# A change to a kernel

A Trainium2 kernel in raw Bass. Each change is traced through the code before it is run; then its result is given, and at the end why.

## The inputs

From the reference program:

~~~python
kernel_name = 'mk_conv_attn_hybrid_d2_conv_nchw128_f0c822'
~~~

The reference program's inputs, by name, type and shape:

~~~text
x: float32 [8, 128, 48, 48]
L0_conv_Wq: float32 [128, 128]
L0_conv_bq: float32 [128]
L0_conv_Wk: float32 [128, 128]
L0_conv_bk: float32 [128]
L0_conv_Wv: float32 [128, 128]
L0_conv_bv: float32 [128]
L0_conv_se_w1: float32 [8, 128]
L0_conv_se_w2: float32 [128, 8]
L0_conv_gamma: float32 [1]
L1_ffn_router_w: float32 [128, 8]
L1_ffn_router_b: float32 [8]
L1_ffn_expert_w: float32 [8, 128, 128]
L1_ffn_expert_b: float32 [8, 128]
~~~

## The kernel

This version passes the check below. Parts that the changes do not touch are left out, as marked.

~~~python
import concourse.bass as bass
from concourse import mybir
from contextlib import ExitStack
F32 = mybir.dt.float32
F32R = mybir.dt.float32r
ALU = mybir.AluOpType
ACT = mybir.ActivationFunctionType
AX = mybir.AxisListType
B, C, NTOK = 8, 128, 48 * 48
E, RED = 8, 8
TILE = 128
NT = NTOK // TILE
BW = 3 * TILE
NB = NTOK // BW
TPB = BW // TILE
LW = 2 * BW
TPS = LW // 128
LB = NTOK // LW
CHUNK = 512
QC = [(a, min(CHUNK, NTOK - a)) for a in range(0, NTOK, CHUNK)]
EC = [(0, CHUNK), (CHUNK, 3 * CHUNK), (4 * CHUNK, NTOK - 4 * CHUNK)]
GN_EPS, LN_EPS = 1e-5, 1e-5
SHIFT = C / 2.0
LAG = 2
LAG0 = 3
PTS = 6
RING0 = 6
ROW_BUFFER = {(0, 0): 1, (0, 1): 0, (1, 0): 3, (1, 1): 2, (2, 0): 4, (2, 1): 4}
def piece_of(j):
    return next(u for u, (a, w) in enumerate(EC) if a <= j * TILE < a + w)
EARLIER_BLOCK = {1: {8: [('uln',)], 10: [('uapply',)], 13: [('ut',)], 16: [('router',)]}, 2: {1: [('gates',)]},
                 3: {6: [('expert', 0)], 9: [('scaled', 0)], 12: [('expert', 1)], 13: [('scaled', 1)]},
                 4: {4: [('expert', 2)], 9: [('scaled', 2)]}}
BASE_TILES = {(1, 9): [0], (2, 6): [1], (3, 6): [2], (4, 6): [3], (5, 6): [4], (5, 14): [5]}
IMAGE = {(4, 17): [('stat', 0)], (5, 4): [('stat', 1)], (5, 10): [('stat', 2), ('stat', 3)], (5, 12): [('stat', 4)], (6,
# ... lines 36 to 38 left out
def values(b, n, j):
    of = {0: (n - 2, [NT - 2]), 1: (n - 2, [NT - 1]), 2: (n - 2, []), NT - 1: (n - 1, [j - LAG0, j - LAG0 + 1])}
    m, tiles = of.get(j, (n - 1, [j - LAG0]))
    if m < 0:
        return []
    return [("pv", b, m, t) for t in tiles] + ([("oevac", b, m)] if NT - 1 in tiles else [])
# ... lines 45 to 84 left out
def statistics(b):
    return [("stat", b, m) for m in range(NB)] + [("gn_mean", b), ("gn_dev", b), ("gn_var", b), ("gn_norm", b),
                                                  ("se_in", b), ("se_out", b)]
def moe(b, m, norm, ut, router, experts):
    s = {router: [("router", b, m)], router + 1: [("gates", b, m)]}
    if ut is not None:
        merge(s, {ut: [("ut", b, m)]})
    if norm is not None:
        merge(s, {norm: [("uln", b, m)], norm + 1: [("uapply", b, m)]})
    for i, slot in enumerate(experts):
        s.setdefault(slot, []).append((("expert", "scaled")[i % 2], b, m, i // 2))
    return s
MOE_SLOTS = [(6, 9, 11, [13, 13, 15, 16, 17, 18]), (22, 25, 26, [28, 28, 31, 31, 32, 33]), (31, 34, 35,
             [37, 38, 39, 40, 41, 42]), (39, 42, 43, [45, 45, 46, 46, 47, 47]), (44, 48, 49, [50, 51, 51, 52, 52, 54])]
O1_SLOTS = [20, 29, 38, 40]
LAST_O1_SLOTS = [20, 23, 38, 40, 48, 56]
LAST_MOE_SLOTS = [(6, 9, 11, [13, 13, 15, 16, 17, 18]), (21, 24, 25, [26, 26, 28, 29, 30, 31]), (27, 32, 33,
                  [34, 35, 36, 37, 37, 39]), (39, 41, 42, [43, 43, 44, 44, 45, 45]), (43, 46, 47,
                  [48, 48, 49, 49, 50, 50]), (48, 51, 52, [57, 57, 58, 60, 60, 62]), (56, 59, 61,
                  [63, 63, 64, 64, 65, 65])]
PROJECT_SLOTS = {0: [('xg', 0)], 2: [('xg', 1)], 4: [('xg', 2)], 10: [('qproj', 0), ('vproj', 0)], 12: [('vproj', 1)],
                 18: [('vproj', 2)], 19: [('vproj', 3), ('qproj', 1)], 20: [('vproj', 4), ('vproj', 5)]}
EARLY_SLOTS = [([12, 14, 15, 16, 17], 17, [20, 21, 23]), ([21, 21, 23, 23, 24], 25, [25, 26, 29]), ([25, 26, 27, 27, 30], 31,
               [32, 34, 37])]
def one_block(b, w):
    return b + 1 == B and w >= (LB - 1) * NT
def source(b, w):
    if TPS <= w < 2 * TPS:
        return w - TPS, 0
    if NT + 2 * TPS <= w < NT + 3 * TPS and b + 1 < B:
        return w - NT - 2 * TPS, 1
    return None
def mirrored(b, w):
    if NT <= w < NT + TPS:
        return w - NT, 0
    if 2 * NT + TPS <= w < 2 * NT + 2 * TPS and b + 1 < B:
        return w - 2 * NT - TPS, 1
    return None
def slot_kind(b, w):
    return "m1" if mirrored(b, w) else "s1"
def early(b):
    s = {}
    for r, (banks, top, exps) in enumerate(EARLY_SLOTS):
        for c, slot in enumerate(banks):
            merge(s, {slot: [("score", b, 0, r, c)]})
        merge(s, {top: [("row_max", b, 0, r)]})
        for u, slot in enumerate(exps):
            merge(s, {slot: [("exp", b, 0, r, u)]})
    return s
def merge(slots, more):
    for slot, steps in more.items():
        slots.setdefault(slot, []).extend(steps)
SOON = ("expert", "scaled", "vproj", "qproj", "score", "row_max", "gates")
FIRST_BLOCK = {0: [('fold', 0)], 1: [('fold', 1)], 4: [('fold', 2), ('foldsplit',)]}
def first_stage():
    s = statistics(0)[:9]
    s.insert(s.index(("gn_mean", 0)) + 1, ("fuse", 0))
    s += [("xgnorm", 0, 0), ("xg", 0, 0), ("xgnorm", 0, 1), ("qproj", 0, 0), ("vproj", 0, 0), ("xg", 0, 1), ("xgnorm", 0, 2),
          ("score", 0, 0, 0, 0), ("xg", 0, 2), ("score", 0, 0, 0, 1), ("score", 0, 0, 0, 2), ("score", 0, 0, 0, 3),
          ("score", 0, 0, 0, 4), ("row_max", 0, 0, 0), ("exp", 0, 0, 0, 0)]
    rest = {8: [("gn_norm", 0)], 10: [("se_in", 0)], 13: [("se_out", 0)], 14: [("spread", 0)]}
    merge(rest, {j: [("vproj", 0, m)] for j, m in {6: 1, 7: 2, 8: 3, 10: 4, 12: 5}.items()})
    return s + [step for j in range(len(QC), NT)
                for step in (attention0(0, 0, j) if j > len(QC) else []) + rest.get(j, [])]
# ... lines 149 to 157 left out
    for m, slot in enumerate(LAST_O1_SLOTS if b + 1 == B else O1_SLOTS):
# ... lines 159 to 189 left out
PLAN = first_stage() + [step for b in range(B) for step in batch(b)]
RAISES = {
# ... lines 192 to 209 left out
    "router": ["ring_full", "logit_max_ready"], "gates": ["gate_exp_ready", "gates_ready"],
    "expert": ["ring_full", "expert_added"], "scaled": ["ring_full", "terms_ready", "terms_paired", "tile_added"],
}
LAST = {"score": "score_ready", "s1": "p1_exp_ready", "o1evac": "o1_chan_ready", "o1half": "o1_chan_ready", "fold": "bias_left", "gn_dev": "gn_dev_ready", "gn_var": "gn_var_ready", "se_in": "se_hidden_ready", "se_out": "se_exp_ready",
        "fuse": "fused_ready", "vproj": "v_lo_ready", "rows": "base_rows_ready",
        "qproj": "q_lo_ready", "pt": "pt_lo_ready", "ot": "o_added", "tnt": "tnt_lo_ready", "o1t": "o1_added",
        "ut": "u_lo_ready", "router": "logit_max_ready", "expert": "expert_added", "scaled": "terms_ready"}
CHAINED = {"stat": 1, "gn_dev": 2, "se_out": 6, "rowsum": 3, "ot": 2, "ln": 6, "o1add": 5, "uln": 6, "router": 8, "gates": 3,
           "expert": 3, "lnapply": 2, "uapply": 2}
LAST_BLOCK, LAST_TILE = (B - 1, NB - 1), ("scaled", B - 1, NB - 1, TPB - 1)
def linked(step):
    return 4 if step == LAST_TILE else CHAINED.get(step[0], 0)
def count():
    order, links, total = {name: {} for names in RAISES.values() for name in names}, {}, 0
    for step in PLAN:
        for name in RAISES[step[0]]:
            order[name][step] = len(order[name]) + 1
        links[step] = total
        total += linked(step)
    return order, links
ORDER, LINKS = count()
RING = list(ORDER["ring_full"])
def ring_order(left):
    order = [0, 1, 2, 3, 4, RING0, RING0 + 1]
    turn = -left % len(order)
    return order[turn:] + order[:turn]
def ring_banks():
    free = [RING0, RING0 + 1, 0, 1, 2, 3, 4]
    had, bank, before = {}, {}, {}
    ring_index = {step: i for i, step in enumerate(RING)}
    ordered = -1
    for step in PLAN:
        kind, b = step[0], step[1]
# ... lines 243 to 256 left out
        if step in ORDER["ring_full"]:
# ... lines 258 to 262 left out
RING_BANK, BANK_BEFORE = ring_banks()
def build(nc, x, tokens, wqkv, channel, se, ew, eb, y):
    ctx = ExitStack()
    with ctx:
        def sb(name, shape, dt=F32):
            return ctx.enter_context(nc.sbuf_tensor(name, shape, dt))
        ps = ctx.enter_context(nc.psum_tensor("ps", [128, 8, 512], F32))
# ... lines 270 to 284 left out
        rw_pair = sb("rw_pair", [128, 2, E], F32R)
        ew_hi = sb("ew_hi", [128, E * 128], F32R)
        ew_lo = sb("ew_lo", [128, E * 128], F32R)
        x_chan = sb("x_chan", [128, NTOK])
        t_tok = sb("t_tok", [128, NT, 128])
        rows_src = sb("rows_src", [128, 2, 128])
# ... lines 291 to 310 left out
        acc = sb("acc", [128, 2, TPB, 128])
        o_chan = sb("o_chan", [128, BW])
        p_rows = row_space[:, 0:5 * NTOK].rearrange("p (s w) -> p s w", s=5)
        terms = p_rows[:, 2, LW:LW + 2 * 5 * 128].rearrange("p (s a w) -> p s a w", s=2, a=5)
        keep = sb("keep", [128, TPS - 1, LW])
# ... lines 316 to 322 left out
        FOLD = E * 128 + E
        fold_w = t_tok[:, 0:9, :].rearrange("p t w -> p (t w)")[:, 0:FOLD]
        fold_b = t_tok[:, 9:18, :].rearrange("p t w -> p (t w)")[:, 0:FOLD]
        ew_stage, rw_stage = fold_w[:, 0:E * 128], fold_w[:, E * 128:FOLD]
# ... lines 327 to 345 left out
        logits = sb("logits", [128, TPB, E])
# ... lines 347 to 353 left out
        gates = sb("gates", [128, 2, TPB, E])
        def signal(name):
            return ctx.enter_context(nc.semaphore(name))
        gn_stats_ready = signal("gn_stats_ready")
        ring_full = signal("ring_full")
# ... lines 359 to 364 left out
        xg_norm_ready = signal("xg_norm_ready")
# ... lines 366 to 378 left out
        q_lo_ready = signal("q_lo_ready")
# ... lines 380 to 383 left out
        pt_lo_ready = signal("pt_lo_ready")
        pv_done = signal("pv_done")
        o_chan_ready = signal("o_chan_ready")
        o_added = signal("o_added")
# ... lines 388 to 400 left out
        o1_added = signal("o1_added")
# ... lines 402 to 405 left out
        u_lo_ready = signal("u_lo_ready")
        logit_max_ready = signal("logit_max_ready")
        gate_exp_ready = signal("gate_exp_ready")
        gates_ready = signal("gates_ready")
        expert_added = signal("expert_added")
        terms_ready = signal("terms_ready")
        terms_paired = signal("terms_paired")
        tile_added = signal("tile_added")
# ... lines 414 to 421 left out
        e_hi_ready = signal("e_hi_ready")
        e_split = signal("e_split")
        w_hi_ready = signal("w_hi_ready")
        w_lo_ready = signal("w_lo_ready")
        vector_chain = signal("vector_chain")
        y_stored = [signal(f"y_stored{i}") for i in range(2)]
        signals = {s.name: s for s in (score_ready, p1_exp_ready, o1_chan_ready, base_rows_ready, fused_ready, bias_left, expert_added, terms_ready, gn_dev_ready, gn_var_ready,
                                       logit_max_ready, o_added, o1_added, pt_lo_ready, q_lo_ready,
# ... lines 430 to 432 left out
        FOLD_PARTS = [(0, 512), (512, 1024), (1024, FOLD)]
        def at(sem, *step):
            return ORDER[sem.name][step]
        def ring_bank(step):
            return ps[:, RING_BANK[step], :]
        def row_part(n, r, a, w):
            if r == TPB - 1 and n % 2 and a >= EC[-1][0]:
                return row_space[:, 5 * NTOK + a - EC[-1][0]:5 * NTOK + a - EC[-1][0] + w]
            return p_rows[:, ROW_BUFFER[r, n % 2], a:a + w]
        def with_bias(step):
            return ring_bank(step)[:, 0:TPB * 130].rearrange("p (t w) -> p t w", w=130)
        def kept(t, which):
            if t < TPS - 1:
                return keep[:, t, :]
            return t_late[:, :, :].rearrange("p t w -> p (t w)") if which else p_rows[:, ROW_BUFFER[2, 0], 0:LW]
        def exponentials(b, w):
            return kept(*source(b, w)) if source(b, w) else p1_f[:, w % 2, :]
        def filled(step):
            return at(ring_full, *step)
        def chained(step, links):
            return LINKS[step] + links
        def term_of(b, m, k, i):
            if ("scaled", b, m, k) == LAST_TILE:
                return keep[:, 0, i * 128:(i + 1) * 128]
            if m == 4:
                slot = k if b + 1 == B else k % 2
                return x_chan[:, (slot * 5 + i) * 128:(slot * 5 + i + 1) * 128]
            return terms[:, (m + k) % 2, i, :]
        def residual(m, k):
            return t_tok[:, TPB * m + k, :] if m < 4 else t_late[:, TPB * (m - 4) + k, :]
        def tile_before(b, m, k, distance):
            if ("scaled", b, m, k) == LAST_TILE:
                return None
            if (b, m) == (B - 1, 4):
                distance = 3
            t = (b * NB + m) * TPB + k - distance
            return (t // (NB * TPB), t // TPB % NB, t % TPB) if t >= 0 else None
        def u_high(b, m):
            return q_hi[:, 0, :] if (b, m) == LAST_BLOCK else u_hi[:, :]
        def u_low(b, m):
            return q_lo[:, 0, :] if (b, m) == LAST_BLOCK else u_lo[:, :]
        def tiled(ap):
            return ap.rearrange("p (t w) -> p t w", w=128)
        @block.sync
        def _(sp):
            def load(b, u):
                cols = slice(u * LW, (u + 1) * LW)
                sp.dma_start(x_chan[:, cols], x[b][:, cols]).then_inc(x_loaded[u], 16)
# ... lines 481 to 483 left out
            load(0, 2)
            sp.dma_start(biases[:, 0:4], channel).then_inc(biases_loaded, 16)
            sp.dma_start(se_sb[:, :], se).then_inc(se_loaded, 16)
            sp.dma_start(fold_b, eb).then_inc(fold_loaded, 16)
            sp.dma_start(fold_w, ew).then_inc(fold_loaded, 16)
            def load_tokens(b, u):
                tiles = slice(0, 4 * TPB) if u == 0 else slice(4 * TPB, NT)
                sp.dma_start(t_tok[:, tiles, :], tokens[b][:, tiles, :]).then_inc(tokens_loaded[u], 16)
            sp.wait_ge(e_split, 2)
            load_tokens(0, 0)
            load_tokens(0, 1)
            def store(b, mb):
                sp.wait_ge(tile_added, at(tile_added, "scaled", b, mb, TPB - 1))
                sp.dma_start(y[b, mb], acc[:, mb % 2, :, :]).then_inc(y_stored[mb % 2], 16)
            for b in range(B):
                if b + 1 < B:
                    sp.wait_ge(xg_norm_ready, at(xg_norm_ready, "xgnorm", b, LB - 1))
                    if b:
                        sp.wait_ge(tile_added, at(tile_added, "scaled", b - 1, 4, TPB - 1))
                    for u in range(LB):
                        load(b + 1, u)
# ... lines 505 to 519 left out
        def _(pool):
# ... lines 521 to 538 left out
            def take(step):
                kind, b = step[0], step[1]
                if kind == "gn_var":
                    pool.wait_ge(gn_var_ready, at(gn_var_ready, *step))
                    pool.tensor_tensor(grstd, gve, minus_half[:, 0:1], ALU.pow).then_inc(gn_rstd_ready, 1)
                if kind == "baset":
                    m = step[2]
                    t = t_tok[:, TPB * m:TPB * (m + 1), :]
                    shape = [128, TPB, 128]
                    pool.wait_ge(base_rows_ready, at(base_rows_ready, "rows", b, 0))
                    pool.wait_ge(tokens_loaded[m // 4], 16 * (b + 1))
                    pool.tensor_tensor(t, t, base_rows[:, 0, :].unsqueeze(1).broadcast_to(shape), ALU.mult)\
                        .then_inc(base_scaled, 1)
                    pool.wait_ge(base_scaled, at(base_scaled, *step))
                    pool.tensor_tensor(t, t, base_rows[:, 1, :].unsqueeze(1).broadcast_to(shape), ALU.add)\
                        .then_inc(base_tok_ready, 1)
                if kind == "ln":
                    pool.wait_ge(ln_var_ready, at(ln_var_ready, *step))
                    pool.tensor_tensor(ln_rs[:, :], ln_ve[:, :], minus_half[:, :], ALU.pow).then_inc(ln_rstd_ready, 1)
                if kind == "scaled" and step != LAST_TILE:
                    m, k = step[2:]
                    term = [term_of(b, m, k, i) for i in range(5)]
                    total, paired = acc[:, m % 2, k, :], at(terms_paired, *step) * 4 - 4
                    pool.wait_ge(terms_ready, at(terms_ready, *step))
                    pool.tensor_tensor(term[0], term[0], term[1], ALU.add).then_inc(terms_paired, 1)
                    pool.tensor_tensor(term[2], term[2], term[3], ALU.add).then_inc(terms_paired, 1)
                    pool.wait_ge(expert_added, at(expert_added, "expert", b, m, k))
                    pool.tensor_tensor(total, total, term[4], ALU.add).then_inc(terms_paired, 1)
                    pool.wait_ge(terms_paired, paired + 2)
                    pool.tensor_tensor(term[0], term[0], term[2], ALU.add).then_inc(terms_paired, 1)
                    pool.wait_ge(terms_paired, paired + 4)
                    pool.tensor_tensor(total, total, term[0], ALU.add).then_inc(tile_added, 1)
                if kind == "uln":
                    pool.wait_ge(u_var_ready, at(u_var_ready, *step))
                    pool.tensor_tensor(u_rs[:, :], u_ve[:, :], minus_half[:, :], ALU.pow).then_inc(u_rstd_ready, 1)
# ... lines 574 to 576 left out
        def _(act):
# ... lines 578 to 582 left out
            def take(step):
# ... lines 584 to 603 left out
                elif kind == "vproj":
                    m = step[2]
                    act.wait_ge(ring_full, filled(step))
                    if m == 0 and b:
                        act.wait_ge(pv_done, at(pv_done, "pv", b - 1, NB - 1, NT - 1))
                    act.activation(v_hi[:, TPB * m:TPB * (m + 1), :], with_bias(step)[:, :, 0:128], ACT.Copy)\
                        .then_inc(v_hi_ready, 1)
                elif kind == "foldsplit":
                    act.wait_ge(bias_folded, 1)
                    act.activation(rw_pair[:, 0, :], rw_stage, ACT.Copy).then_inc(e_hi_ready, 1)
                    act.activation(ew_hi[:, :], ew_stage, ACT.Copy).then_inc(e_hi_ready, 1)
                elif kind == "qproj":
                    n = step[2]
                    if not b and not n:
                        act.wait_ge(fused_ready, 3)
                    act.wait_ge(ring_full, filled(step))
                    act.activation(q_hi[:, n % 2, :], ring_bank(step)[:, 0:BW], ACT.Identity,
                                   bias=biases[:, 5:6]).then_inc(q_hi_ready, 1)
# ... lines 622 to 693 left out
                elif kind == "o1evac":
# ... lines 695 to 698 left out
                    act.activation(o1_chan[ib % 2].rearrange("p (s w) -> p s w", s=2), ps[:, 4:6, 0:BW],
                                   ACT.Copy).then_inc(o1_chan_ready, 1)
                elif kind == "ut":
                    act.wait_ge(ring_full, filled(step))
                    act.activation(u_high(b, step[2]), ring_bank(step)[:, 0:BW], ACT.Identity,
                                   bias=plus_one[:, :]).then_inc(u_hi_ready, 1)
                elif kind == "gates":
                    act.wait_ge(logit_max_ready, at(logit_max_ready, "router", *step[1:]))
                    act.activation(gexp[:, :, :], centred[:, :, :], ACT.Exp).then_inc(gate_exp_ready, 1)
                elif kind == "scaled":
                    m, k = step[2:]
                    act.wait_ge(ring_full, filled(step))
                    if k == 0:
                        act.wait_ge(gates_ready, at(gates_ready, "gates", b, m))
                    earlier = tile_before(b, m, k, 2)
                    if earlier:
                        act.wait_ge(tile_added, at(tile_added, "scaled", *earlier))
                    for e in range(E // 2):
                        ins = act.activation(term_of(b, m, k, e), ring_bank(step)[:, e * 128:(e + 1) * 128],
                                             ACT.Identity, scale=gates[:, m % 2, k, E // 2 + e:E // 2 + e + 1])
                    ins.then_inc(terms_ready, 1)
            for step in PLAN:
                take(step)
        @block.vector
        def _(dve):
            dve.wait_ge(consts_made, 11)
            def take(step):
                kind, b = step[0], step[1]
                links = [0]
                def link(ins):
                    links[0] += 1
                    ins.then_inc(vector_chain, 1)
# ... lines 731 to 752 left out
                elif kind == "foldsplit":
# ... lines 754 to 756 left out
                    dve.wait_ge(e_hi_ready, 2)
                    dve.tensor_tensor(rw_pair[:, 1, :], rw_stage, rw_pair[:, 0, :], ALU.subtract).then_inc(e_split, 1)
                    dve.tensor_tensor(ew_lo[:, :], ew_stage, ew_hi[:, :], ALU.subtract).then_inc(e_split, 1)
                elif kind == "gn_dev":
                    dve.wait_ge(gn_stats_ready, at(gn_stats_ready, "gn_mean", b))
                    dve.wait_ge(ring_full, filled(step))
                    bank = ring_bank(step)[:, 0:1]
                    link(dve.tensor_copy(gmean, bank))
# ... lines 765 to 847 left out
                        dve.wait_ge(tile_added, at(tile_added, "scaled", b - 1, 3, TPB - 1))
# ... lines 849 to 952 left out
                elif kind == "o1add":
# ... lines 954 to 962 left out
                    for k in range(TPB):
# ... lines 964 to 966 left out
                        if k < TPB - 1:
                            link(ins)
                    ins.then_inc(o1_added, 1)
                elif kind == "ut":
                    dve.wait_ge(u_hi_ready, at(u_hi_ready, *step))
                    dve.scalar_tensor_tensor(out=u_low(b, step[2]), in0=ring_bank(step)[:, 0:BW], scalar=1.0,
                                             in1=u_high(b, step[2]), op0=ALU.add, op1=ALU.subtract).then_inc(u_lo_ready, 1)
                elif kind == "router":
                    m = step[2]
                    dve.wait_ge(ring_full, filled(step))
                    shape = [128, TPB, E]
                    link(dve.tensor_reduce(logits[:, :, :],
                                           ring_bank(step)[:, 0:TPB * 2 * E].rearrange("p (t h e) -> p t e h", h=2,
                                                                                       e=E), AX.X, ALU.add))
                    dve.wait_ge(vector_chain, chained(step, links[0]))
                    link(dve.tensor_reduce(lmax[:, :], logits[:, :, :], AX.X, ALU.max))
                    dve.wait_ge(vector_chain, chained(step, links[0]))
                    dve.tensor_tensor(centred[:, :, :], logits[:, :, :],
                                      lmax[:, :].unsqueeze(2).broadcast_to(shape),
                                      ALU.subtract).then_inc(logit_max_ready, 1)
                    own = logits[:, :, :].unsqueeze(3).broadcast_to([128, TPB, E, E])
                    other = logits[:, :, :].unsqueeze(2).broadcast_to([128, TPB, E, E])
# ... lines 989 to 1013 left out
                elif kind == "expert":
                    m, k = step[2:]
                    dve.wait_ge(ring_full, filled(step))
                    if k == 0:
                        dve.wait_ge(gates_ready, at(gates_ready, "gates", b, m))
                        if b or m >= 2:
                            dve.wait_ge(y_stored[m % 2], 16 * (b * (NB // 2) + m // 2))
                    earlier = tile_before(b, m, k, 2)
                    if earlier:
                        dve.wait_ge(tile_added, at(tile_added, "scaled", *earlier))
                    sums = acc[:, m % 2, k, :], term_of(b, m, k, 4)
                    for e in range(E // 2):
                        term = ring_bank(step)[:, e * 128:(e + 1) * 128]
                        gate = gates[:, m % 2, k, e:e + 1]
                        if e >= 2:
                            dve.wait_ge(vector_chain, chained(step, links[0] - 1))
                        if e == 1:
                            ins = dve.tensor_scalar(sums[1], term, gate, None, ALU.mult)
# ... lines 1032 to 1035 left out
                        if e < E // 2 - 1:
                            link(ins)
                    ins.then_inc(expert_added, 1)
                elif step == LAST_TILE:
                    m, k = step[2:]
                    term = [term_of(b, m, k, i) for i in range(5)]
                    total = acc[:, m % 2, k, :]
                    dve.wait_ge(expert_added, at(expert_added, "expert", b, m, k))
                    link(dve.tensor_tensor(total, total, term[4], ALU.add))
                    dve.wait_ge(terms_ready, at(terms_ready, *step))
                    link(dve.tensor_tensor(term[0], term[0], term[1], ALU.add))
                    link(dve.tensor_tensor(term[2], term[2], term[3], ALU.add))
                    dve.wait_ge(vector_chain, chained(step, links[0]))
                    link(dve.tensor_tensor(term[0], term[0], term[2], ALU.add))
                    dve.wait_ge(vector_chain, chained(step, links[0]))
                    dve.tensor_tensor(total, total, term[0], ALU.add).then_inc(tile_added, 1)
                assert links[0] == linked(step), (kind, links[0])
            for step in PLAN:
                take(step)
        @block.tensor
        def _(pe):
            pe.wait_ge(consts_made, 11)
            def three(out, lhs_hi, lhs_lo, rhs_hi, rhs_lo, start=True, stop=True):
                pe.matmul(out, lhs_hi, rhs_hi, start=start, stop=False)
                pe.matmul(out, lhs_hi, rhs_lo, start=False, stop=False)
                return pe.matmul(out, lhs_lo, rhs_hi, start=False, stop=stop)
            def wait_ring(step):
                for earlier in BANK_BEFORE[step]:
                    kind, *rest = earlier
                    pe.wait_ge(signals[LAST[kind]], at(signals[LAST[kind]], {"o1t": "o1add"}.get(kind, kind), *rest))
            def wait_slot(b, w):
                if mirrored(b, w):
                    pe.wait_ge(p1_lo_ready, at(p1_lo_ready, "p1low", b, w))
                else:
                    pe.wait_ge(p1_exp_ready, at(p1_exp_ready, "s1", b, w))
            def transpose3(step, src):
                wait_ring(step)
                for k in range(TPB):
                    ins = pe.transpose(ring_bank(step)[:, k * 128:(k + 1) * 128], src(k), ident[:, :])
                ins.then_inc(ring_full, 1)
            def project(out, m):
                cols = slice(m * BW, (m + 1) * BW)
                return three(out, fused_hi[:, :], fused_lo[:, :], xg_hi[:, cols], xg_lo[:, cols])
            def take(step):
# ... lines 1080 to 1225 left out
                elif kind == "ut":
                    pe.wait_ge(u_tok_ready, at(u_tok_ready, "uapply", b, step[2]))
                    transpose3(step, lambda k: u_tok[:, k, :])
                elif kind == "router":
                    m = step[2]
                    if not b and not m:
                        pe.wait_ge(e_split, 2)
                    pe.wait_ge(u_lo_ready, at(u_lo_ready, "ut", b, m))
                    wait_ring(step)
                    for k in range(TPB):
                        tile = slice(k * 128, (k + 1) * 128)
                        out = ring_bank(step)[:, k * 2 * E:(k + 1) * 2 * E]
                        pe.matmul(out, u_low(b, m)[:, tile], rw_pair[:, :, :], start=True, stop=False)
                        ins = pe.matmul(out, u_high(b, m)[:, tile], rw_pair[:, :, :], start=False, stop=True)
                    ins.then_inc(ring_full, 1)
                elif kind in ("expert", "scaled"):
                    m, k = step[2:]
                    half = kind == "scaled"
                    wait_ring(step)
                    tile = slice(k * 128, (k + 1) * 128)
                    cols = slice(half * 512, (half + 1) * 512)
                    out = ring_bank(step)
                    three(out, u_high(b, m)[:, tile], u_low(b, m)[:, tile], ew_hi[:, cols], ew_lo[:, cols]).then_inc(ring_full, 1)
            for step in PLAN:
                take(step)
_INS = ["x", "tokens", "wqkv", "channel", "se", "ew", "eb"]
def kernel(x, L0_conv_Wq, L0_conv_bq, L0_conv_Wk, L0_conv_bk, L0_conv_Wv, L0_conv_bv, L0_conv_se_w1, L0_conv_se_w2,
# ... lines 1253 to 1256 left out
    def rows(a):
        return np.broadcast_to(np.asarray(a, dtype=np.float32).reshape(1, -1), (C, np.asarray(a).size))
# ... lines 1259 to 1274 left out
    for name in _INS:
        arrays[name] = np.ascontiguousarray(laid[name])
        args.append(nc.dram_tensor(name, arrays[name].shape, F32, kind="ExternalInput").ap())
    out = nc.dram_tensor("y", (B, NB, TILE, BW), F32, kind="ExternalOutput").ap()
# ... lines 1279 to 1283 left out
~~~

## The check

Each version is built for the chip and then run in the instruction-level simulator with its race detector on. The run must end, and the outputs must be finite and agree with the reference within bounds. A version can fail by a data race, a semaphore race, a deadlock, NaN or inf, wrong values, a read of memory that it has not written, or a refusal by the build. The simulator fills memory that was never written with NaN and refuses most reads of bytes that still belong to an earlier tile.

## Change 1, to the kernel above

~~~diff
--- before.py
+++ after.py
@@ -28,7 +28,8 @@
 ROW_BUFFER = {(0, 0): 1, (0, 1): 0, (1, 0): 3, (1, 1): 2, (2, 0): 4, (2, 1): 4}
 def piece_of(j):
     return next(u for u, (a, w) in enumerate(EC) if a <= j * TILE < a + w)
-EARLIER_BLOCK = {1: {8: [('uln',)], 10: [('uapply',)], 13: [('ut',)], 16: [('router',)]}, 2: {1: [('gates',)]},
+EARLIER_BLOCK = {1: {8: [('uln',)], 10: [('uapply',)], 13: [('ut',)], 15: [('mix', 0)], 16: [('mix', 1)], 17: [('mix', 2), ('router',)]},
+                 2: {1: [('gates',)]},
                  3: {6: [('expert', 0)], 9: [('scaled', 0)], 12: [('expert', 1)], 13: [('scaled', 1)]},
                  4: {4: [('expert', 2)], 9: [('scaled', 2)]}}
 BASE_TILES = {(1, 9): [0], (2, 6): [1], (3, 6): [2], (4, 6): [3], (5, 6): [4], (5, 14): [5]}
@@ -85,8 +86,11 @@
 def statistics(b):
     return [("stat", b, m) for m in range(NB)] + [("gn_mean", b), ("gn_dev", b), ("gn_var", b), ("gn_norm", b),
                                                   ("se_in", b), ("se_out", b)]
-def moe(b, m, norm, ut, router, experts):
-    s = {router: [("router", b, m)], router + 1: [("gates", b, m)]}
+def moe(b, m, norm, ut, mixes, experts):
+    s = {}
+    for k, slot in enumerate(mixes):
+        s.setdefault(slot, []).append(("mix", b, m, k))
+    merge(s, {mixes[-1]: [("router", b, m)], mixes[-1] + 1: [("gates", b, m)]})
     if ut is not None:
         merge(s, {ut: [("ut", b, m)]})
     if norm is not None:
@@ -94,18 +98,20 @@
     for i, slot in enumerate(experts):
         s.setdefault(slot, []).append((("expert", "scaled")[i % 2], b, m, i // 2))
     return s
-MOE_SLOTS = [(6, 9, 11, [13, 13, 15, 16, 17, 18]), (22, 25, 26, [28, 28, 31, 31, 32, 33]), (31, 34, 35,
-             [37, 38, 39, 40, 41, 42]), (39, 42, 43, [45, 45, 46, 46, 47, 47]), (44, 48, 49, [50, 51, 51, 52, 52, 54])]
+MOE_SLOTS = [(6, 9, [10, 11, 11], [13, 13, 15, 16, 17, 18]), (22, 24, [25, 26, 26], [28, 28, 31, 31, 32, 33]),
+             (31, 34, [35, 35, 36], [38, 38, 39, 40, 41, 42]), (39, 42, [43, 43, 44], [46, 46, 47, 48, 49, 49]),
+             (44, 49, [50, 50, 51], [52, 53, 53, 54, 54, 55])]
 O1_SLOTS = [20, 29, 38, 40]
 LAST_O1_SLOTS = [20, 23, 38, 40, 48, 56]
-LAST_MOE_SLOTS = [(6, 9, 11, [13, 13, 15, 16, 17, 18]), (21, 24, 25, [26, 26, 28, 29, 30, 31]), (27, 32, 33,
-                  [34, 35, 36, 37, 37, 39]), (39, 41, 42, [43, 43, 44, 44, 45, 45]), (43, 46, 47,
-                  [48, 48, 49, 49, 50, 50]), (48, 51, 52, [57, 57, 58, 60, 60, 62]), (56, 59, 61,
-                  [63, 63, 64, 64, 65, 65])]
+LAST_MOE_SLOTS = [(6, 9, [10, 11, 11], [13, 13, 15, 16, 17, 18]), (21, 24, [25, 25, 26], [28, 28, 29, 30, 31, 31]),
+                  (27, 32, [33, 33, 34], [35, 36, 36, 37, 38, 39]), (39, 41, [42, 42, 43], [44, 44, 45, 45, 46, 46]),
+                  (43, 47, [48, 48, 49], [50, 50, 51, 51, 52, 52]), (49, 53, [54, 54, 55], [57, 57, 58, 60, 60, 62]),
+                  (56, 59, [60, 61, 61], [63, 63, 64, 64, 65, 65])]
 PROJECT_SLOTS = {0: [('xg', 0)], 2: [('xg', 1)], 4: [('xg', 2)], 10: [('qproj', 0), ('vproj', 0)], 12: [('vproj', 1)],
                  18: [('vproj', 2)], 19: [('vproj', 3), ('qproj', 1)], 20: [('vproj', 4), ('vproj', 5)]}
 EARLY_SLOTS = [([12, 14, 15, 16, 17], 17, [20, 21, 23]), ([21, 21, 23, 23, 24], 25, [25, 26, 29]), ([25, 26, 27, 27, 30], 31,
                [32, 34, 37])]
+GATED = 3
 def one_block(b, w):
     return b + 1 == B and w >= (LB - 1) * NT
 def source(b, w):
@@ -134,7 +140,7 @@
 def merge(slots, more):
     for slot, steps in more.items():
         slots.setdefault(slot, []).extend(steps)
-SOON = ("expert", "scaled", "vproj", "qproj", "score", "row_max", "gates")
+SOON = ("mix", "router", "expert", "scaled", "vproj", "qproj", "score", "row_max", "gates")
 FIRST_BLOCK = {0: [('fold', 0)], 1: [('fold', 1)], 4: [('fold', 2), ('foldsplit',)]}
 def first_stage():
     s = statistics(0)[:9]
@@ -207,18 +213,18 @@
     "o1half": ["o1_chan_ready"],
     "o1t": ["ring_full"], "o1add": ["o1_added"], "uln": ["u_var_ready", "u_rstd_ready"], "uapply": ["u_tok_ready"],
     "ut": ["ring_full", "u_hi_ready", "u_lo_ready"],
-    "router": ["ring_full", "logit_max_ready"], "gates": ["gate_exp_ready", "gates_ready"],
+    "mix": ["ring_full", "mix_terms_ready", "logits_ready"], "router": ["logit_max_ready"], "gates": ["gate_exp_ready", "gates_ready"],
     "expert": ["ring_full", "expert_added"], "scaled": ["ring_full", "terms_ready", "terms_paired", "tile_added"],
 }
 LAST = {"score": "score_ready", "s1": "p1_exp_ready", "o1evac": "o1_chan_ready", "o1half": "o1_chan_ready", "fold": "bias_left", "gn_dev": "gn_dev_ready", "gn_var": "gn_var_ready", "se_in": "se_hidden_ready", "se_out": "se_exp_ready",
         "fuse": "fused_ready", "vproj": "v_lo_ready", "rows": "base_rows_ready",
         "qproj": "q_lo_ready", "pt": "pt_lo_ready", "ot": "o_added", "tnt": "tnt_lo_ready", "o1t": "o1_added",
-        "ut": "u_lo_ready", "router": "logit_max_ready", "expert": "expert_added", "scaled": "terms_ready"}
-CHAINED = {"stat": 1, "gn_dev": 2, "se_out": 6, "rowsum": 3, "ot": 2, "ln": 6, "o1add": 5, "uln": 6, "router": 8, "gates": 3,
-           "expert": 3, "lnapply": 2, "uapply": 2}
+        "ut": "u_lo_ready", "mix": "logits_ready", "expert": "expert_added", "scaled": "terms_ready"}
+CHAINED = {"stat": 1, "gn_dev": 2, "se_out": 6, "rowsum": 3, "ot": 2, "ln": 6, "o1add": 5, "uln": 6, "router": 7, "gates": 3,
+           "expert": 2, "lnapply": 2, "uapply": 2}
 LAST_BLOCK, LAST_TILE = (B - 1, NB - 1), ("scaled", B - 1, NB - 1, TPB - 1)
 def linked(step):
-    return 4 if step == LAST_TILE else CHAINED.get(step[0], 0)
+    return 5 if step == LAST_TILE else CHAINED.get(step[0], 0)
 def count():
     order, links, total = {name: {} for names in RAISES.values() for name in names}, {}, 0
     for step in PLAN:
@@ -282,12 +288,13 @@
         biases = sb("biases", [128, 8])
         se_sb = sb("se_sb", [128, RED + 128])
         w1_sb, w2_sb = se_sb[:, 0:RED], se_sb[0:RED, RED:RED + 128]
-        rw_pair = sb("rw_pair", [128, 2, E], F32R)
-        ew_hi = sb("ew_hi", [128, E * 128], F32R)
-        ew_lo = sb("ew_lo", [128, E * 128], F32R)
+        FOLD = E * 128 + E
+        ew_hi = sb("ew_hi", [128, FOLD], F32R)
+        ew_lo = sb("ew_lo", [128, FOLD], F32R)
         x_chan = sb("x_chan", [128, NTOK])
         t_tok = sb("t_tok", [128, NT, 128])
-        rows_src = sb("rows_src", [128, 2, 128])
+        rows_src = x_chan[:, 0:256].rearrange("p (a w) -> p a w", a=2)
+        mix_last = sb("mix_last", [128, 256])
         base_rows = sb("base_rows", [128, 2, 128])
         t_late = sb("t_late", [128, 2 * TPB, 128])
         xg_hi = sb("xg_hi", [128, NTOK], F32R)
@@ -311,7 +318,7 @@
         acc = sb("acc", [128, 2, TPB, 128])
         o_chan = sb("o_chan", [128, BW])
         p_rows = row_space[:, 0:5 * NTOK].rearrange("p (s w) -> p s w", s=5)
-        terms = p_rows[:, 2, LW:LW + 2 * 5 * 128].rearrange("p (s a w) -> p s a w", s=2, a=5)
+        terms = p_rows[:, 2, LW:LW + 1024].rearrange("p (s w) -> p s w", s=2)
         keep = sb("keep", [128, TPS - 1, LW])
         ones = t_late[:, 0, :]
         p1_f = p_rows[:, 0, 0:2 * LW].rearrange("p (s w) -> p s w", s=2)
@@ -320,10 +327,8 @@
         p1_hi = pt_hi[:, :, :].rearrange("p (s a) w -> p s (a w)", a=2)
         p1_lo = pt_lo[:, :, :].rearrange("p (s a) w -> p s (a w)", a=2)
         w_stage = p_rows[:, 0, 0:384].rearrange("p (a w) -> p a w", a=3)
-        FOLD = E * 128 + E
         fold_w = t_tok[:, 0:9, :].rearrange("p t w -> p (t w)")[:, 0:FOLD]
         fold_b = t_tok[:, 9:18, :].rearrange("p t w -> p (t w)")[:, 0:FOLD]
-        ew_stage, rw_stage = fold_w[:, 0:E * 128], fold_w[:, E * 128:FOLD]
         wait_carrier = sb("wait_carrier", [128, 1])
         gn_raw = sb("gn_raw", [128, NB, 6])
         gn_mv = sb("gn_mv", [128, 2])
@@ -404,6 +409,8 @@
         u_tok_ready = signal("u_tok_ready")
         u_hi_ready = signal("u_hi_ready")
         u_lo_ready = signal("u_lo_ready")
+        mix_terms_ready = signal("mix_terms_ready")
+        logits_ready = signal("logits_ready")
         logit_max_ready = signal("logit_max_ready")
         gate_exp_ready = signal("gate_exp_ready")
         gates_ready = signal("gates_ready")
@@ -426,7 +433,7 @@
         vector_chain = signal("vector_chain")
         y_stored = [signal(f"y_stored{i}") for i in range(2)]
         signals = {s.name: s for s in (score_ready, p1_exp_ready, o1_chan_ready, base_rows_ready, fused_ready, bias_left, expert_added, terms_ready, gn_dev_ready, gn_var_ready,
-                                       logit_max_ready, o_added, o1_added, pt_lo_ready, q_lo_ready,
+                                       logits_ready, mix_terms_ready, o_added, o1_added, pt_lo_ready, q_lo_ready,
                                        se_exp_ready, se_hidden_ready, tnt_lo_ready, u_lo_ready,
                                        v_lo_ready)}
         block = ctx.enter_context(nc.Block())
@@ -452,12 +459,26 @@
         def chained(step, links):
             return LINKS[step] + links
         def term_of(b, m, k, i):
+            return terms_of(b, m, k)[:, i * 128:(i + 1) * 128]
+        def terms_of(b, m, k):
             if ("scaled", b, m, k) == LAST_TILE:
-                return keep[:, 0, i * 128:(i + 1) * 128]
+                return keep[:, 0, 0:512]
             if m == 4:
                 slot = k if b + 1 == B else k % 2
-                return x_chan[:, (slot * 5 + i) * 128:(slot * 5 + i + 1) * 128]
-            return terms[:, (m + k) % 2, i, :]
+                return x_chan[:, slot * 512:(slot + 1) * 512]
+            return terms[:, (m + k) % 2, :]
+        def mix_pair(m, k):
+            if m == 4:
+                return x_chan[:, 2 * LW + k * 256:2 * LW + (k + 1) * 256]
+            return mix_last[:, :] if k == TPB - 1 else p_rows[:, 2, LW + 1024 + k * 256:LW + 1280 + k * 256]
+        def mix_term(m, k, i):
+            return mix_pair(m, k)[:, i * 128:(i + 1) * 128]
+        def mix_block_before(b, m):
+            if m == 4:
+                return (b - 1, 4) if b else None
+            if m == 0:
+                return (b - 1, 5) if b else None
+            return (b, 3 if m == 5 else m - 1)
         def residual(m, k):
             return t_tok[:, TPB * m + k, :] if m < 4 else t_late[:, TPB * (m - 4) + k, :]
         def tile_before(b, m, k, distance):
@@ -489,7 +510,7 @@
             def load_tokens(b, u):
                 tiles = slice(0, 4 * TPB) if u == 0 else slice(4 * TPB, NT)
                 sp.dma_start(t_tok[:, tiles, :], tokens[b][:, tiles, :]).then_inc(tokens_loaded[u], 16)
-            sp.wait_ge(e_split, 2)
+            sp.wait_ge(e_split, 1)
             load_tokens(0, 0)
             load_tokens(0, 1)
             def store(b, mb):
@@ -497,7 +518,7 @@
                 sp.dma_start(y[b, mb], acc[:, mb % 2, :, :]).then_inc(y_stored[mb % 2], 16)
             for b in range(B):
                 if b + 1 < B:
-                    sp.wait_ge(xg_norm_ready, at(xg_norm_ready, "xgnorm", b, LB - 1))
+                    sp.wait_ge(ring_full, filled(("rows", b, 0)))
                     if b:
                         sp.wait_ge(tile_added, at(tile_added, "scaled", b - 1, 4, TPB - 1))
                     for u in range(LB):
@@ -557,17 +578,22 @@
                     pool.tensor_tensor(ln_rs[:, :], ln_ve[:, :], minus_half[:, :], ALU.pow).then_inc(ln_rstd_ready, 1)
                 if kind == "scaled" and step != LAST_TILE:
                     m, k = step[2:]
-                    term = [term_of(b, m, k, i) for i in range(5)]
+                    term, mixed = terms_of(b, m, k), mix_pair(m, k)
                     total, paired = acc[:, m % 2, k, :], at(terms_paired, *step) * 4 - 4
+                    gate = gates[:, m % 2, k, 2 * GATED:E].unsqueeze(2).broadcast_to([128, 2, 128])
+                    pool.wait_ge(gates_ready, at(gates_ready, "gates", b, m))
+                    pool.wait_ge(mix_terms_ready, at(mix_terms_ready, "mix", b, m, k))
+                    pool.tensor_tensor(tiled(mixed), tiled(mixed), gate, ALU.mult).then_inc(terms_paired, 1)
                     pool.wait_ge(terms_ready, at(terms_ready, *step))
-                    pool.tensor_tensor(term[0], term[0], term[1], ALU.add).then_inc(terms_paired, 1)
-                    pool.tensor_tensor(term[2], term[2], term[3], ALU.add).then_inc(terms_paired, 1)
+                    pool.wait_ge(terms_paired, paired + 1)
+                    pool.tensor_tensor(term[:, 0:256], term[:, 0:256], mixed, ALU.add).then_inc(terms_paired, 1)
                     pool.wait_ge(expert_added, at(expert_added, "expert", b, m, k))
-                    pool.tensor_tensor(total, total, term[4], ALU.add).then_inc(terms_paired, 1)
                     pool.wait_ge(terms_paired, paired + 2)
-                    pool.tensor_tensor(term[0], term[0], term[2], ALU.add).then_inc(terms_paired, 1)
+                    pool.tensor_tensor(term[:, 0:256], term[:, 0:256], term[:, 256:512], ALU.add).then_inc(terms_paired, 1)
+                    pool.wait_ge(terms_paired, paired + 3)
+                    pool.tensor_tensor(term[:, 0:128], term[:, 0:128], term[:, 128:256], ALU.add).then_inc(terms_paired, 1)
                     pool.wait_ge(terms_paired, paired + 4)
-                    pool.tensor_tensor(total, total, term[0], ALU.add).then_inc(tile_added, 1)
+                    pool.tensor_tensor(total, total, term[:, 0:128], ALU.add).then_inc(tile_added, 1)
                 if kind == "uln":
                     pool.wait_ge(u_var_ready, at(u_var_ready, *step))
                     pool.tensor_tensor(u_rs[:, :], u_ve[:, :], minus_half[:, :], ALU.pow).then_inc(u_rstd_ready, 1)
@@ -610,8 +636,7 @@
                         .then_inc(v_hi_ready, 1)
                 elif kind == "foldsplit":
                     act.wait_ge(bias_folded, 1)
-                    act.activation(rw_pair[:, 0, :], rw_stage, ACT.Copy).then_inc(e_hi_ready, 1)
-                    act.activation(ew_hi[:, :], ew_stage, ACT.Copy).then_inc(e_hi_ready, 1)
+                    act.activation(ew_hi[:, :], fold_w, ACT.Copy).then_inc(e_hi_ready, 1)
                 elif kind == "qproj":
                     n = step[2]
                     if not b and not n:
@@ -702,6 +727,12 @@
                     act.wait_ge(ring_full, filled(step))
                     act.activation(u_high(b, step[2]), ring_bank(step)[:, 0:BW], ACT.Identity,
                                    bias=plus_one[:, :]).then_inc(u_hi_ready, 1)
+                elif kind == "mix":
+                    m, k = step[2:]
+                    act.wait_ge(ring_full, filled(step))
+                    if mix_block_before(b, m):
+                        act.wait_ge(tile_added, at(tile_added, "scaled", *mix_block_before(b, m), k))
+                    act.activation(mix_pair(m, k), ring_bank(step)[:, 0:256], ACT.Copy).then_inc(mix_terms_ready, 1)
                 elif kind == "gates":
                     act.wait_ge(logit_max_ready, at(logit_max_ready, "router", *step[1:]))
                     act.activation(gexp[:, :, :], centred[:, :, :], ACT.Exp).then_inc(gate_exp_ready, 1)
@@ -713,9 +744,9 @@
                     earlier = tile_before(b, m, k, 2)
                     if earlier:
                         act.wait_ge(tile_added, at(tile_added, "scaled", *earlier))
-                    for e in range(E // 2):
+                    for e in range(GATED):
                         ins = act.activation(term_of(b, m, k, e), ring_bank(step)[:, e * 128:(e + 1) * 128],
-                                             ACT.Identity, scale=gates[:, m % 2, k, E // 2 + e:E // 2 + e + 1])
+                                             ACT.Identity, scale=gates[:, m % 2, k, GATED + e:GATED + e + 1])
                     ins.then_inc(terms_ready, 1)
             for step in PLAN:
                 take(step)
@@ -754,9 +785,8 @@
                     dve.wait_ge(bias_left, len(FOLD_PARTS))
                     dve.scalar_tensor_tensor(out=fold_w, in0=fold_b, scalar=1.0 / C, in1=fold_w, op0=ALU.mult,
                                              op1=ALU.add).then_inc(bias_folded, 1)
-                    dve.wait_ge(e_hi_ready, 2)
-                    dve.tensor_tensor(rw_pair[:, 1, :], rw_stage, rw_pair[:, 0, :], ALU.subtract).then_inc(e_split, 1)
-                    dve.tensor_tensor(ew_lo[:, :], ew_stage, ew_hi[:, :], ALU.subtract).then_inc(e_split, 1)
+                    dve.wait_ge(e_hi_ready, 1)
+                    dve.tensor_tensor(ew_lo[:, :], fold_w, ew_hi[:, :], ALU.subtract).then_inc(e_split, 1)
                 elif kind == "gn_dev":
                     dve.wait_ge(gn_stats_ready, at(gn_stats_ready, "gn_mean", b))
                     dve.wait_ge(ring_full, filled(step))
@@ -971,14 +1001,14 @@
                     dve.wait_ge(u_hi_ready, at(u_hi_ready, *step))
                     dve.scalar_tensor_tensor(out=u_low(b, step[2]), in0=ring_bank(step)[:, 0:BW], scalar=1.0,
                                              in1=u_high(b, step[2]), op0=ALU.add, op1=ALU.subtract).then_inc(u_lo_ready, 1)
+                elif kind == "mix":
+                    m, k = step[2:]
+                    dve.wait_ge(ring_full, filled(step))
+                    dve.tensor_copy(logits[:, k, :], ring_bank(step)[:, 256:256 + E]).then_inc(logits_ready, 1)
                 elif kind == "router":
                     m = step[2]
-                    dve.wait_ge(ring_full, filled(step))
                     shape = [128, TPB, E]
-                    link(dve.tensor_reduce(logits[:, :, :],
-                                           ring_bank(step)[:, 0:TPB * 2 * E].rearrange("p (t h e) -> p t e h", h=2,
-                                                                                       e=E), AX.X, ALU.add))
-                    dve.wait_ge(vector_chain, chained(step, links[0]))
+                    dve.wait_ge(logits_ready, at(logits_ready, "mix", b, m, TPB - 1))
                     link(dve.tensor_reduce(lmax[:, :], logits[:, :, :], AX.X, ALU.max))
                     dve.wait_ge(vector_chain, chained(step, links[0]))
                     dve.tensor_tensor(centred[:, :, :], logits[:, :, :],
@@ -1021,8 +1051,8 @@
                     earlier = tile_before(b, m, k, 2)
                     if earlier:
                         dve.wait_ge(tile_added, at(tile_added, "scaled", *earlier))
-                    sums = acc[:, m % 2, k, :], term_of(b, m, k, 4)
-                    for e in range(E // 2):
+                    sums = acc[:, m % 2, k, :], term_of(b, m, k, GATED)
+                    for e in range(GATED):
                         term = ring_bank(step)[:, e * 128:(e + 1) * 128]
                         gate = gates[:, m % 2, k, e:e + 1]
                         if e >= 2:
@@ -1033,20 +1063,24 @@
                             ins = dve.scalar_tensor_tensor(out=sums[e % 2], in0=term, scalar=gate,
                                                            in1=sums[e % 2] if e else residual(m, k),
                                                            op0=ALU.mult, op1=ALU.add)
-                        if e < E // 2 - 1:
+                        if e < GATED - 1:
                             link(ins)
                     ins.then_inc(expert_added, 1)
                 elif step == LAST_TILE:
                     m, k = step[2:]
-                    term = [term_of(b, m, k, i) for i in range(5)]
+                    term = [term_of(b, m, k, i) for i in range(GATED + 1)]
                     total = acc[:, m % 2, k, :]
                     dve.wait_ge(expert_added, at(expert_added, "expert", b, m, k))
-                    link(dve.tensor_tensor(total, total, term[4], ALU.add))
+                    link(dve.tensor_tensor(total, total, term[GATED], ALU.add))
+                    dve.wait_ge(mix_terms_ready, at(mix_terms_ready, "mix", b, m, k))
                     dve.wait_ge(terms_ready, at(terms_ready, *step))
+                    for i in range(2):
+                        link(dve.scalar_tensor_tensor(out=term[i], in0=mix_term(m, k, i), scalar=gates[:, m % 2, k, 6 + i:7 + i],
+                                                      in1=term[i], op0=ALU.mult, op1=ALU.add))
+                    dve.wait_ge(vector_chain, chained(step, links[0] - 2))
+                    link(dve.tensor_tensor(total, total, term[2], ALU.add))
+                    dve.wait_ge(vector_chain, chained(step, links[0] - 1))
                     link(dve.tensor_tensor(term[0], term[0], term[1], ALU.add))
-                    link(dve.tensor_tensor(term[2], term[2], term[3], ALU.add))
-                    dve.wait_ge(vector_chain, chained(step, links[0]))
-                    link(dve.tensor_tensor(term[0], term[0], term[2], ALU.add))
                     dve.wait_ge(vector_chain, chained(step, links[0]))
                     dve.tensor_tensor(total, total, term[0], ALU.add).then_inc(tile_added, 1)
                 assert links[0] == linked(step), (kind, links[0])
@@ -1063,6 +1097,8 @@
                 for earlier in BANK_BEFORE[step]:
                     kind, *rest = earlier
                     pe.wait_ge(signals[LAST[kind]], at(signals[LAST[kind]], {"o1t": "o1add"}.get(kind, kind), *rest))
+                    if kind == "mix":
+                        pe.wait_ge(mix_terms_ready, at(mix_terms_ready, *earlier))
             def wait_slot(b, w):
                 if mirrored(b, w):
                     pe.wait_ge(p1_lo_ready, at(p1_lo_ready, "p1low", b, w))
@@ -1226,26 +1262,24 @@
                 elif kind == "ut":
                     pe.wait_ge(u_tok_ready, at(u_tok_ready, "uapply", b, step[2]))
                     transpose3(step, lambda k: u_tok[:, k, :])
-                elif kind == "router":
-                    m = step[2]
+                elif kind == "mix":
+                    m, k = step[2:]
                     if not b and not m:
-                        pe.wait_ge(e_split, 2)
+                        pe.wait_ge(e_split, 1)
                     pe.wait_ge(u_lo_ready, at(u_lo_ready, "ut", b, m))
                     wait_ring(step)
-                    for k in range(TPB):
-                        tile = slice(k * 128, (k + 1) * 128)
-                        out = ring_bank(step)[:, k * 2 * E:(k + 1) * 2 * E]
-                        pe.matmul(out, u_low(b, m)[:, tile], rw_pair[:, :, :], start=True, stop=False)
-                        ins = pe.matmul(out, u_high(b, m)[:, tile], rw_pair[:, :, :], start=False, stop=True)
-                    ins.then_inc(ring_full, 1)
+                    tile = slice(k * 128, (k + 1) * 128)
+                    cols = slice(2 * GATED * 128, FOLD)
+                    three(ring_bank(step)[:, 0:256 + E], u_high(b, m)[:, tile], u_low(b, m)[:, tile], ew_hi[:, cols],
+                          ew_lo[:, cols]).then_inc(ring_full, 1)
                 elif kind in ("expert", "scaled"):
                     m, k = step[2:]
-                    half = kind == "scaled"
                     wait_ring(step)
                     tile = slice(k * 128, (k + 1) * 128)
-                    cols = slice(half * 512, (half + 1) * 512)
-                    out = ring_bank(step)
-                    three(out, u_high(b, m)[:, tile], u_low(b, m)[:, tile], ew_hi[:, cols], ew_lo[:, cols]).then_inc(ring_full, 1)
+                    a = GATED * 128 if kind == "scaled" else 0
+                    cols = slice(a, a + GATED * 128)
+                    three(ring_bank(step)[:, 0:GATED * 128], u_high(b, m)[:, tile], u_low(b, m)[:, tile], ew_hi[:, cols],
+                          ew_lo[:, cols]).then_inc(ring_full, 1)
             for step in PLAN:
                 take(step)
 _INS = ["x", "tokens", "wqkv", "channel", "se", "ew", "eb"]
~~~

### Trace

1. Hunks in order.
- EARLIER_BLOCK, `moe`, the slot tables and SOON: `router` is replaced by three `mix` steps and a bank-less `router`.
- RAISES, LAST, CHAINED: `mix` raises ring_full, mix_terms_ready and logits_ready. `router` has 7 links, `expert` 2, the last tile 5.
- SBUF: rw_pair is folded into ew_hi and ew_lo [128,1032]. rows_src becomes x_chan[:,0:256]. mix_last is new and `terms` is [128,2,512].
- Helpers: terms_of, mix_pair, mix_block_before.
- SP: e_split wait 1; the x load waits on the `rows` ring_full.
- Pool: a gated multiply and a new add tree.
- ACT: one fold split, a `mix` evacuation, three scaled terms.
- DVE: one fold split, a `mix` logit copy, a shorter router, three experts, a new last tile.
- PE: `mix` with N=264, experts with N=384, an extra ring wait.

2. Space and names. rw_pair takes 2·8·4 = 64 bytes away and the two wider ew tensors add 2·8·4 = 64. rows_src gives back 1024 bytes and mix_last takes 1024. Growth is zero. FOLD is defined before its first use, and x_chan before rows_src.

3. Are the weight columns right? FOLD = 1032. DVE takes 0:384, ACT 384:768 and mix 768:1032, which is experts 6 and 7 plus eight router columns. 264 fp32 outputs fit one 512-column bank. `three` starts with `start=True` and adds two products. The former router also had lo·lo, a tiny term. The values hold.

4. Fold split counts. ACT raises e_hi_ready once and DVE waits for 1. DVE raises e_split once, while SP and PE wait for 1. `ew_lo` reads fold_w after bias_folded and ew_hi after its semaphore. Both are satisfied.

5. Chain counts. Router drops one link, 8 to 7, and its logits come through `logits_ready` at k=2. Expert links at e=0 and e=1, which is 2. At e=2 it waits for `links[0] - 1` = 1, the e=0 result it extends. The last tile links 1+2+1+1 = 5. Its waits are base+1 before total is rewritten, base+3 before term0+term1, and base+5 before the final add. The asserted count agrees.

6. Pool counts. Per tile, terms_paired rises by the multiply (+1), the add of mixed (+2), the add of 256:512 (+3) and the halves (+4), and tile_added follows. The waits are paired+1, +2, +3 and +4. Term 3, the DVE partial, is read after `expert_added`; terms 0 to 2 after `terms_ready`. Every expert is added exactly once. The gate operand broadcasts to [128,2,128] and lies in SBUF, as Pool requires.

7. Can `gates` be rewritten under Pool's new read? The parity slot returns after two blocks. DVE's expert (m+1,1) waits for tile_added of (m,2), because tile_before uses distance 2, and it precedes gates (m+2). For (7,4) the distance is 3, so expert k=2 at slot 60 waits for (3,2), ahead of gates (7,5) at 62. The wait in `expert` closes this.

8. Bounds and reuse of mix_pair. In p_rows slot 2, k=0 covers 1792:2048 and k=1 covers 2048:2304, ending at NTOK. k=2 is mix_last. For m=4, x_chan 1536:2304 sits above three 512-wide term slots ending at 1536. Reuse: (b,0) waits for (b-1,5), (b,5) for (b,3), and (b,4) for (b-1,4), tile by tile. In slot order (b,2) mixes at 43 after (b,1) finishes at 42, and (b,3) at 50 after (b,2) at 49. In the last batch (7,5) mixes at 60 after (7,3) at 52. None of these waits looks ahead in the plan.

9. u_hi reuse. Slot 49 now holds both scaled (b,2,2) and ut (b,3). Slot 42 already held scaled (b,1,2) and ut (b,2), with `scaled` in SOON. The sort is in the left-out part of `batch`, so nothing is concluded against it.

10. rows_src inside x_chan. The load of x(b+1) waits for `filled(("rows", b, 0))`, so PE has finished reading rows_src. It still waits for scaled (b-1,4), which covers Pool's reads of the x_chan terms and mix. The writer of rows_src and its place against xgnorm (b,0) are in left-out lines of `take` and `batch`. In the first stage `spread` at j=14 follows the three xgnorm steps. No fault is visible.

11. Ring reuse. `wait_ring` for a `mix` predecessor waits for logits_ready and also mix_terms_ready at the same step, so PE does not overwrite while either reader works. That closes the writer side.

12. Is the reader side of the same bank ordered? ACT runs `act.wait_ge(ring_full, filled(step))`, then perhaps tile_added, then `act.activation(mix_pair(m, k), ring_bank(step)[:, 0:256], ACT.Copy)`. DVE runs `dve.wait_ge(ring_full, filled(step))`, then `dve.tensor_copy(logits[:, k, :], ring_bank(step)[:, 256:256 + E])`. Both read RING_BANK of one step on 128 partitions, so in all four quadrants. For (0,0,0) mix_block_before gives None, so both engines are released by the same ring_full value and nothing else. DVE has no wait for mix_terms_ready, and ACT none for logits_ready.

13. Does reading distinct columns excuse it? The Trainium skill's PSUM page says that ScalarE and VectorE on one bank and quadrant at once raise PSUM_COLLISION, reads against reads included and disjoint columns too, and that colliding reads mostly return wrong data. Compare `ut` and `ut` low: there DVE waits for `u_hi_ready` before reading the bank ACT read. `expert` and `scaled` use one bank per engine. `mix` is the printed step where two engines read one bank unordered. The 256-column ACT read is long beside the 8-column copy, so overlap is likely on any tile where both engines are idle at the fill.

14. Could another wait order them? The ACT tile_added wait concerns Pool, not DVE's copy of this step. The DVE router waits only for its own copies. Later meetings, gates among them, come after both reads. The pair stays unordered for each of the 144 mix steps.

15. Weighing. Counts, space, regions and slot order close. The open place is the unordered ACT and DVE read of one PSUM bank in `mix`, first met at mix (0,0,0). The forecast is a PSUM bank conflict; the doubt is whether the detector counts two reads.

Verdict before the run: it fails with a data race (chance of passing: 42 in 100).

### Result

The version failed with a data race.

~~~text
PsumBankConflict: PSUM bank conflict (core 0): Activation READ(ps) and the earlier DVE READ(ps) both use PSUM bank 6, partitions 0-31, and nothing orders them: the earlier instruction is DVE instruction #484 and engine Activation is only synchronized with DVE instructions through #483.
Prior Instruction I-11363 : DVE TensorCopy wait:S[ring_full]>=256 out=[dt.float32@logits_set:[[24, 128], [1, 8]]] in=[dt.float32@ps_set+3328:[[4096, 128], [1, 8]]]  update:S[logits_ready]++1
Current Instruction I-3233 : ACT Activation wait:S[ring_full]>=256 out=[dt.float32@row_space_set+6400:[[11776, 128], [1, 256]]] in=[dt.float32@ps_set+3072:[[4096, 128], [1, 256]], 0, 1, 0] func=ActivationFunctionType.Copy  update:S[mix_terms_ready]++1
~~~

## Trying a fix

Step 12 found it. Bank 6 starts at 3072; ACT reads there, DVE at 3328, column 256, both released by ring_full>=256. ACT's output offset 6400 = 2·2304+768+1024 marks a mix step's k=0. DVE must wait for that step's `mix_terms_ready` before its `tensor_copy`.

~~~diff
--- before.py
+++ after.py
@@ -1005,4 +1005,5 @@
                     m, k = step[2:]
                     dve.wait_ge(ring_full, filled(step))
+                    dve.wait_ge(mix_terms_ready, at(mix_terms_ready, *step))
                     dve.tensor_copy(logits[:, k, :], ring_bank(step)[:, 256:256 + E]).then_inc(logits_ready, 1)
                 elif kind == "router":
~~~

The DVE copy now follows the completed ACT read in every `mix` step, and PE still waits for both before refilling the bank. No count or byte changes. The same-step wait makes no cycle, since ACT waits only for PE and earlier tiles. The remaining risk is a hidden second fault: the reused `x_chan` and `p_rows` regions have users in left-out lines. A pass is somewhat more likely than not. Chance of passing: 66 in 100.

The patched version passed the check.

The run confirms that ordering the DVE copy behind the ACT read closes the conflict and shows no second fault; the patched version was not run on a chip. The patch cures the fault and keeps both evacuations on their engines. DVE now also stands behind ACT's wait for `tile_added` where `mix_block_before` names a block. No other step whose two readers are both printed needs the same mend; the DVE lines of `vproj` and `qproj` are left out.

## Why change 1 failed

The deciding rule is the one on the Trainium skill's PSUM page that step 13 cites, and the simulator's detector applies it. Before the change the router's bank had one reader after the fill, DVE's `tensor_reduce`, so no second wait was needed.

A chip is exposed too: by that page an actual overlap raises `PSUM_COLLISION` and mostly gives colliding readers wrong data. Whether these two overlap in time is not run.

The trace in hindsight. Step 12 decided it, by placing both reads behind the same `ring_full` value with no wait between them. Step 13 supplied the rule, and step 14 rightly found no other wait that orders the pair.

The doubt in step 15, "whether the detector counts two reads", is settled: it does. The message gives k = 0 and a block other than m = 4, but does not name the step; `mix` (0,0,0) is likely. Steps 7 and 8 rest on a guess about which slot-table entry serves which block, since that loop is left out. Steps 9 and 10 left their order open for the same reason; the patched version passed with those lines as they were. Likely overlap in step 13 is a guess about timing.

To carry over. When a change packs two results into one PSUM bank, on the same 32-partition quadrant, and gives them to different engines to evacuate, look for a wait, direct or through other steps, that orders the two readers; a shared fill semaphore and disjoint columns do not order them.
